# Group schedule of the attention phase: part of the next slot's row-max work moved ahead into the previous group, and scan units paced at two rates

A Trainium2 kernel in raw Bass, reviewed for correctness before it was run.

## The reference

~~~python
import numpy as np
import jax
import jax.numpy as jnp
def _softmax(x, axis=-1):
    return jax.nn.softmax(x, axis=axis)
def _gelu(x):
    return jax.nn.gelu(x, approximate=True)
def _silu(x):
    return jax.nn.silu(x)
def _sigmoid(x):
    return jax.nn.sigmoid(x)
def _layernorm(x, axis=-1, eps=1e-05):
    m = jnp.mean(x, axis=axis, keepdims=True)
    v = jnp.var(x, axis=axis, keepdims=True)
    return (x - m) / jnp.sqrt(v + eps)
def _scatter_add(tgt, idx, src, axis=0):
    return tgt.at[idx].add(src)
def _segment_sum(src, seg, n):
    return jax.ops.segment_sum(src, seg, n)
kernel_name = 'mk_seq_preln_d1_jaxref_r4_46ddff'
def setup_inputs(seed: int=0):
    np.random.seed(seed)
    _w = jnp.asarray
    def _L0_attn_setup():
        import jax, jax.numpy as jnp
        import numpy as np
        B, L, D, H = (1, 512, 256, 16)
        d = D // H
        def _forward(x, Wqkv_w, Wqkv_b, out_w, out_b, W_static, Lambda_raw, Gamma, gate_w1, gate_b1, gate_w2, gate_b2):
            Bb, Ll, Dm = x.shape
            Hh = Gamma.shape[0]
            dd = Dm // Hh
            scale = 1.0 / np.sqrt(dd)
            qkv = (x @ Wqkv_w + Wqkv_b).reshape(Bb, Ll, 3, Hh, dd)
            q = jnp.transpose(qkv[:, :, 0], (0, 2, 1, 3))
            k = jnp.transpose(qkv[:, :, 1], (0, 2, 1, 3))
            v = jnp.transpose(qkv[:, :, 2], (0, 2, 1, 3))
            scores = jnp.einsum('bhid,bhjd->bhij', q, k) * scale
            causal_mask = jnp.triu(jnp.full((Ll, Ll), -10000.0, dtype=scores.dtype), 1)
            attn = jax.nn.softmax(scores + causal_mask, axis=-1)
            y_softmax = jnp.einsum('bhij,bhjd->bhid', attn, v)
            retention = 1.0 - jax.nn.sigmoid(Lambda_raw)
            k_stp = k * scale
            def step(state, inp):
                q_t, k_t, v_t = inp
                hebbian = v_t[..., :, None] * k_t[..., None, :]
                state = retention * state + Gamma * hebbian
                y_t = jnp.einsum('bhij,bhj->bhi', W_static + state, q_t)
                return (state, y_t)
            state0 = jnp.zeros((Bb, Hh, dd, dd), x.dtype)
            qT = jnp.moveaxis(q, 2, 0)
            kT = jnp.moveaxis(k_stp, 2, 0)
            vT = jnp.moveaxis(v, 2, 0)
            _, ys = jax.lax.scan(step, state0, (qT, kT, vT))
            y_stp = jnp.moveaxis(ys, 0, 2)
            g = jax.nn.gelu(x @ gate_w1 + gate_b1, approximate=False)
            alpha = jax.nn.sigmoid(g @ gate_w2 + gate_b2)
            alpha = jnp.transpose(alpha, (0, 2, 1))[..., None]
            y = alpha * y_softmax + (1.0 - alpha) * y_stp
            y = jnp.transpose(y, (0, 2, 1, 3)).reshape(Bb, Ll, Dm)
            return y @ out_w + out_b
        key = jax.random.key(seed)
        ks = jax.random.split(key, 8)
        s = 1.0 / np.sqrt(D)
        return {'x': jax.random.normal(ks[0], (B, L, D), jnp.float32), 'Wqkv_w': jax.random.normal(ks[1], (D, 3 * D), jnp.float32) * s, 'Wqkv_b': jnp.zeros((3 * D,), jnp.float32), 'out_w': jax.random.normal(ks[2], (D, D), jnp.float32) * s, 'out_b': jnp.zeros((D,), jnp.float32), 'W_static': jnp.zeros((H, d, d), jnp.float32), 'Lambda_raw': jax.random.uniform(ks[3], (H, d, d), jnp.float32, -3.0, 3.0), 'Gamma': jax.random.uniform(ks[4], (H, d, d), jnp.float32, -0.5 / np.sqrt(d), 0.5 / np.sqrt(d)), 'gate_w1': jax.random.normal(ks[5], (D, D // 2), jnp.float32) * s, 'gate_b1': jnp.zeros((D // 2,), jnp.float32), 'gate_w2': jax.random.normal(ks[6], (D // 2, H), jnp.float32) * (1.0 / np.sqrt(D // 2)), 'gate_b2': jnp.zeros((H,), jnp.float32)}
    _L0_attn_in = _L0_attn_setup()
    def _L0_ffn_setup():
        import jax, jax.numpy as jnp
        import numpy as np
        FP8_MAX = 448.0
        def quant_fp8(x):
            amax = jnp.max(jnp.abs(x)).astype(jnp.float32)
            scale = jnp.minimum(FP8_MAX / jnp.maximum(amax, 1e-12), FP8_MAX)
            x_fp8 = jnp.clip(x * scale, -FP8_MAX, FP8_MAX).astype(jnp.float8_e4m3fn)
            return (x_fp8, 1.0 / scale)
        key = jax.random.key(seed)
        k1, k2, k3 = jax.random.split(key, 3)
        B, S, IN, OUT = (4, 2048, 256, 256)
        input = jax.random.normal(k1, (B, S, IN), dtype=jnp.float32)
        bound = 1.0 / np.sqrt(IN)
        weight = jax.random.uniform(k2, (OUT, IN), dtype=jnp.float32, minval=-bound, maxval=bound)
        bias = jax.random.uniform(k3, (OUT,), dtype=jnp.float32, minval=-bound, maxval=bound)
        return {'input': input, 'weight': weight, 'bias': bias}
    _L0_ffn_in = _L0_ffn_setup()
    _d = {'L0_attn_x': _L0_attn_in['x'], 'L0_attn_Wqkv_w': _L0_attn_in['Wqkv_w'], 'L0_attn_Wqkv_b': _L0_attn_in['Wqkv_b'], 'L0_attn_out_w': _L0_attn_in['out_w'], 'L0_attn_out_b': _L0_attn_in['out_b'], 'L0_attn_W_static': _L0_attn_in['W_static'], 'L0_attn_Lambda_raw': _L0_attn_in['Lambda_raw'], 'L0_attn_Gamma': _L0_attn_in['Gamma'], 'L0_attn_gate_w1': _L0_attn_in['gate_w1'], 'L0_attn_gate_b1': _L0_attn_in['gate_b1'], 'L0_attn_gate_w2': _L0_attn_in['gate_w2'], 'L0_attn_gate_b2': _L0_attn_in['gate_b2'], 'L0_ffn_weight': _L0_ffn_in['weight'], 'L0_ffn_bias': _L0_ffn_in['bias']}
    _x0 = _d['L0_attn_x']
    _d['L0_attn_x'] = jax.random.normal(jax.random.fold_in(jax.random.key(seed), 1), (1, 4096, 256), dtype=_x0.dtype)
    del _x0
    return _d
def reference(L0_attn_x, L0_attn_Wqkv_w, L0_attn_Wqkv_b, L0_attn_out_w, L0_attn_out_b, L0_attn_W_static, L0_attn_Lambda_raw, L0_attn_Gamma, L0_attn_gate_w1, L0_attn_gate_b1, L0_attn_gate_w2, L0_attn_gate_b2, L0_ffn_weight, L0_ffn_bias):
    def _L0_attn_ref(x, Wqkv_w, Wqkv_b, out_w, out_b, W_static, Lambda_raw, Gamma, gate_w1, gate_b1, gate_w2, gate_b2):
        import jax, jax.numpy as jnp
        import numpy as np
        B, L, D, H = (1, 512, 256, 16)
        d = D // H
        def _forward(x, Wqkv_w, Wqkv_b, out_w, out_b, W_static, Lambda_raw, Gamma, gate_w1, gate_b1, gate_w2, gate_b2):
            Bb, Ll, Dm = x.shape
            Hh = Gamma.shape[0]
            dd = Dm // Hh
            scale = 1.0 / np.sqrt(dd)
            qkv = (x @ Wqkv_w + Wqkv_b).reshape(Bb, Ll, 3, Hh, dd)
            q = jnp.transpose(qkv[:, :, 0], (0, 2, 1, 3))
            k = jnp.transpose(qkv[:, :, 1], (0, 2, 1, 3))
            v = jnp.transpose(qkv[:, :, 2], (0, 2, 1, 3))
            scores = jnp.einsum('bhid,bhjd->bhij', q, k) * scale
            causal_mask = jnp.triu(jnp.full((Ll, Ll), -10000.0, dtype=scores.dtype), 1)
            attn = jax.nn.softmax(scores + causal_mask, axis=-1)
            y_softmax = jnp.einsum('bhij,bhjd->bhid', attn, v)
            retention = 1.0 - jax.nn.sigmoid(Lambda_raw)
            k_stp = k * scale
            def step(state, inp):
                q_t, k_t, v_t = inp
                hebbian = v_t[..., :, None] * k_t[..., None, :]
                state = retention * state + Gamma * hebbian
                y_t = jnp.einsum('bhij,bhj->bhi', W_static + state, q_t)
                return (state, y_t)
            state0 = jnp.zeros((Bb, Hh, dd, dd), x.dtype)
            qT = jnp.moveaxis(q, 2, 0)
            kT = jnp.moveaxis(k_stp, 2, 0)
            vT = jnp.moveaxis(v, 2, 0)
            _, ys = jax.lax.scan(step, state0, (qT, kT, vT))
            y_stp = jnp.moveaxis(ys, 0, 2)
            g = jax.nn.gelu(x @ gate_w1 + gate_b1, approximate=False)
            alpha = jax.nn.sigmoid(g @ gate_w2 + gate_b2)
            alpha = jnp.transpose(alpha, (0, 2, 1))[..., None]
            y = alpha * y_softmax + (1.0 - alpha) * y_stp
            y = jnp.transpose(y, (0, 2, 1, 3)).reshape(Bb, Ll, Dm)
            return y @ out_w + out_b
        return _forward(x, Wqkv_w, Wqkv_b, out_w, out_b, W_static, Lambda_raw, Gamma, gate_w1, gate_b1, gate_w2, gate_b2)
    def _L0_ffn_ref(input, weight, bias):
        import jax, jax.numpy as jnp
        import numpy as np
        FP8_MAX = 448.0
        def quant_fp8(x):
            amax = jnp.max(jnp.abs(x)).astype(jnp.float32)
            scale = jnp.minimum(FP8_MAX / jnp.maximum(amax, 1e-12), FP8_MAX)
            x_fp8 = jnp.clip(x * scale, -FP8_MAX, FP8_MAX).astype(jnp.float8_e4m3fn)
            return (x_fp8, 1.0 / scale)
        prev_shape = input.shape
        x2d = input.reshape(-1, weight.shape[1])
        w_fp8, w_scale = quant_fp8(weight)
        x_fp8, x_scale = quant_fp8(x2d)
        acc = jnp.matmul(x_fp8.astype(jnp.float32), w_fp8.astype(jnp.float32).T)
        out2d = (acc * (x_scale * w_scale) + bias).astype(jnp.bfloat16)
        out = out2d.reshape(*prev_shape[:-1], weight.shape[0]).astype(input.dtype)
        return out
    x = L0_attn_x
    x = x + _L0_attn_ref(_layernorm(x, axis=-1), L0_attn_Wqkv_w, L0_attn_Wqkv_b, L0_attn_out_w, L0_attn_out_b, L0_attn_W_static, L0_attn_Lambda_raw, L0_attn_Gamma, L0_attn_gate_w1, L0_attn_gate_b1, L0_attn_gate_w2, L0_attn_gate_b2)
    x = x + _L0_ffn_ref(_layernorm(x, axis=-1), L0_ffn_weight, L0_ffn_bias)
    return x
_drawn_inputs = setup_inputs
def setup_inputs(seed=0):
    import zlib
    import numpy as np
    out = dict(_drawn_inputs(seed))
    spreads = {'L0_attn_Wqkv_b': (0.0, 0.1),
     'L0_attn_out_b': (0.0, 0.1),
     'L0_attn_W_static': (0.0, 0.1),
     'L0_attn_gate_b1': (0.0, 0.653),
     'L0_attn_gate_b2': (0.0, 0.567)}
    factors = {}
    for name, (base, spread) in spreads.items():
        noise = np.random.default_rng([zlib.crc32(name.encode()), seed]).standard_normal(out[name].shape)
        drawn = base * np.exp(spread * noise) if base else spread * noise
        out[name] = jnp.asarray(drawn.astype(out[name].dtype))
    for name, factor in factors.items():
        out[name] = (out[name] * factor).astype(out[name].dtype)
    return out
~~~

## The kernel before

This version passed the check below.

Parts that the change does not touch are left out, as marked.

~~~python
from contextlib import ExitStack
import concourse.bass as bass
from concourse import mybir
F32 = mybir.dt.float32
BF16 = mybir.dt.bfloat16
I32 = mybir.dt.int32
ALU = mybir.AluOpType
ACT = mybir.ActivationFunctionType
AX = mybir.AxisListType
P = 128
T, D, H = 4096, 256, 16
HD = D // H
CH = 512
NCH = T // CH
TPC = CH // P
NT = T // P
GH = 4
NG = H // GH
HALF = 2
HPH = H // HALF
GATE = D // 2
VW = 32
SPLIT_Q = (0, 0, 1, 1, 0, 2)
SPLIT_K = (0, 1, 0, 1, 2, 0)
KS = len(SPLIT_Q) * HD
KR = KS + 2
SCALE = HD ** -0.5
MASKED = -10000.0 / SCALE
EPS = 1e-5
FP8_MAX = 448.0
FP8_MIN_NORMAL = 2.0 ** -6
ROUND_TO_3_BITS = 1.5 * 2.0 ** 20
EXPONENT_BITS = 0x7F800000
ORDER = (3, 4, 5, 6, 7, 2, 1, 0)
FIRST = ORDER[0] + 1
FIRST_USERS = 2
LONG_END = NCH - FIRST + 1
KEY_TILES = tuple(TPC * (c + 1) for c in ORDER)
TILE_AT = tuple(sum(KEY_TILES[:s]) for s in range(NCH))
TILES = sum(KEY_TILES)
MAXES = tuple(GH * TPC * (c + 1) for c in ORDER)
MAX_AT = tuple(sum(MAXES[:s]) for s in range(NCH))
N_MAX = sum(MAXES)
LEAD = 4
UNITS = 64
BURST = 16
N_BURST = UNITS // BURST
BURST_PARTS = 5
P_SLOTS = 3
S_BANKS = 3
M_BANKS = 3
RING = 4
UNITS_PER_CHUNK = 7
STORES_PER_CHUNK = 16 * (3 + 3 + NG)
LOADS_PER_CHUNK = 16 * (2 + NG)
N_WEIGHTS = 13
PAD = 1024
SHIFTED = 16 * 2
FIRST_USE = ("first", "long", "rest")
LOADS = {
    "k_first": (range(FIRST), TILE_AT[FIRST_USERS], 60 - TILES),
    "q3": ((3,), TILE_AT[1], 66 - TILES),
    "v_first": (range(FIRST), TILE_AT[FIRST_USERS], 72 - TILES),
    "q4": ((4,), TILE_AT[2], 74 - TILES),
    "q5": ((5,), TILE_AT[3], 80 - TILES),
    "q6": ((6,), TILE_AT[4], 92 - TILES),
    "k_long": (range(FIRST, NCH), TILE_AT[LONG_END], 114 - TILES),
    "v_long": (range(FIRST, NCH), TILE_AT[LONG_END], 120 - TILES),
    "q7": ((7,), TILE_AT[LONG_END], 122 - TILES),
    "k_rest": (range(FIRST), TILES, 1),
    "v_rest": (range(FIRST), TILES, 7),
    "q2": ((2,), TILES, 20), "q1": ((1,), TILES, 26), "q0": ((0,), TILES, 32),
}
EARLY = [name for name in LOADS if LOADS[name][2] < 0]
LATER = [name for name in LOADS if LOADS[name][2] >= 0]
def transfers(name):
    return 1 if name[0] == "v" else len(SPLIT_K)
def first_steps():
    loads = [("load", 0, name, n) for name in EARLY for n in range(transfers(name))]
    return loads[:13] + [("load_units", 0, 0)] + loads[13:] \
        + [("max", 0, 0, n) for n in range(MAXES[0])] \
        + [("fold", 0, 0), ("shift_turn", 0, 0), ("shift_split", 0, 0)]
def group_steps(last):
    steps, turns, release = [], [], []
    def leave_bank():
        while release:
            steps.append(release.pop()[1])
    def emit(step, event=True):
        steps.append(step)
        if not event:
            return
        for x in turns + release:
            x[0] -= 1
        if release and release[0][0] <= 0:
            leave_bank()
        if turns and turns[0][0] <= 0 and not release and not bursting:
            _, turn, lag, leave = turns.pop(0)
            steps.append(turn)
            release.append([lag, leave])
    bursting = []
    todo = [(0, s, n) for s in range(1, NCH) for n in range(MAXES[s])]
    deadlines = [(TILE_AT[s] - LEAD, MAX_AT[s] + MAXES[s] - MAXES[0]) for s in range(1, NCH)]
    if not last:
        todo += [(1, 0, n) for n in range(MAXES[0])]
        deadlines.append((TILES - LEAD, N_MAX))
    total = len(todo)
    def max_items(n):
        for _ in range(min(n, len(todo))):
            d, s, i = todo.pop(0)
            emit(("max", d, s, i))
            if i == MAXES[s] - 1:
                emit(("fold", d, s), event=False)
                turns.append([8, ("shift_turn", d, s), 4, ("shift_split", d, s)])
    slots = []
    for b in range(N_BURST):
        slots += [("unit", b * BURST + i) for i in range(BURST)] + [None] * 3 + [("burst", b)]
    slots_total, slots_due = len(slots), 0.0
    pending = None
    for s in range(NCH):
        for kt in range(KEY_TILES[s]):
            t = TILE_AT[s] + kt
            for d, names in ((0, LATER), (1, [] if last else EARLY)):
                for name in names:
                    n = t - LOADS[name][2] - d * TILES
                    if 0 <= n < transfers(name):
                        emit(("load", d, name, n), event=False)
            done = total - len(todo)
            need = max([(m - done) / max(at - t, 1) for at, m in deadlines if m > done], default=0)
            n = min(int(-(-need // 1)), len(todo))
            slots_due += slots_total / (TILES - LEAD)
            while slots and slots_due >= 1:
                slots_due -= 1
                item = slots.pop(0)
                if item and item[0] == "unit":
                    emit(("unit", 0, item[1]), event=False)
                elif item:
                    leave_bank()
                    bursting.append(item)
                    for part in range(BURST_PARTS):
                        steps.append(("burst", 0, item[1], part))
                        if part == BURST_PARTS - 1:
                            bursting.pop()
                        max_items(2)
            done = total - len(todo) - done
            n = max(n - done, 0)
            share = [n * (i + 1) // 5 - n * i // 5 for i in range(5)]
            for h in range(GH):
                emit(("scores", 0, s, kt, h))
                max_items(share[h])
            if pending:
                emit(("values", 0) + pending)
                if pending[1] == KEY_TILES[pending[0]] - 1:
                    emit(("out_evac", 0, pending[0]), event=False)
                    turns.append([6, ("out_turn", 0, pending[0]), 5, ("out_norm", 0, pending[0])])
            pending = (s, kt)
            max_items(share[GH])
    assert not slots and not todo
    emit(("values", 0) + pending)
    emit(("out_evac", 0, NCH - 1), event=False)
    leave_bank()
    for _, turn, _, leave in turns:
        steps += [turn, leave]
    steps += [("out_turn", 0, NCH - 1), ("out_norm", 0, NCH - 1)]
    return steps
def bank_uses(steps):
    uses = [x for x in steps if x[0] in ("shift_turn", "out_turn") or x[0] == "burst" and x[3] == 0]
    return {x[:3]: n for n, x in enumerate(uses)}
FIRST_STEPS, STEPS, LAST_STEPS = first_steps(), group_steps(False), group_steps(True)
BANK_FIRST = bank_uses(FIRST_STEPS)
N_BANK = len(bank_uses(STEPS))
BANK_STEPS = {x: n + len(BANK_FIRST) for x, n in bank_uses(STEPS).items()}
BANK_LAST = {x: n + len(BANK_FIRST) for x, n in bank_uses(LAST_STEPS).items()}
def preln_attention_ffn_kernel(nc, x, wqkv, bqkv, out_w, out_b, w_static, lam, gamma, gate_w1,
                               gate_b1, gate_w2, gate_b2, ffn_wt, ffn_b, out):
    ctx = ExitStack()
    with ctx:
        def sb(name, shape, dt=F32, where=ctx):
            return where.enter_context(nc.sbuf_tensor(name, shape, dt))
        def sem(name):
            return ctx.enter_context(nc.semaphore(name))
        PS = ctx.enter_context(nc.psum_tensor("PS", [P, 8, CH], F32))
        qk_parts = nc.dram_tensor("qk_parts", [3, 2 * D, T], BF16).ap()
        qkv_t = nc.dram_tensor("qkv_t", [3 * D, T], F32).ap()
        v_rows = nc.dram_tensor("v_rows", [NG, P, NT, GH * VW], F32).ap()
        y_soft = nc.dram_tensor("y_soft", [NG, T, GH * HD], F32).ap()
        y_stp_t = nc.dram_tensor("y_stp_t", [HALF, P, PAD + T], F32).ap()
        ident = sb("ident", [P, P])
        ident_bf = sb("ident_bf", [P, P], BF16)
        mask_qk = sb("mask_qk", [P, P], BF16)
        mask_kq = sb("mask_kq", [P, P], BF16)
        same_head = sb("same_head", [P, HPH])
        retention = sb("retention", [P, HALF * HD])
        sum_j = sb("sum_j", [P, HALF, HD, VW])
        static_j = sb("static_j", [P, HALF, P])
        carry = sb("carry", [P, HALF * HD])
        alpha = sb("alpha", [P, NT, H])
        outw_sb = sb("outw_sb", [P, HALF, D])
        outb_sb = sb("outb_sb", [P, D])
        ffnb_sb = sb("ffnb_sb", [P, D])
        wq = sb("wq", [P, HALF, D], BF16)
        w_step = sb("w_step", [P, 1])
        neg_half = sb("neg_half", [P, TPC])
        weights_loaded = sem("weights_loaded")
        beats = sem("beats")
        credits = {}
        def free_sem(name, credit):
            s = sem(name)
            credits[name] = (s, credit)
            return s
        x_loaded = [sem(f"x_loaded{k}") for k in range(2)]
        stored = [free_sem(f"stored{k}", STORES_PER_CHUNK) for k in range(2)]
        stats_done, mv_done, rstd_done = sem("stats_done"), sem("mv_done"), sem("rstd_done")
        var_done, var2 = sem("var_done"), sem("var2")
        xn_ready = free_sem("xn_ready", 2)
        xnt_ready = free_sem("xnt_ready", 4)
        xnt_evac = free_sem("xnt_evac", 2)
        proj_ready = free_sem("proj_ready", 2 * UNITS_PER_CHUNK)
        proj_evac = free_sem("proj_evac", UNITS_PER_CHUNK)
        high_done, rest1_done, mid_done = sem("high_done"), sem("rest1_done"), sem("mid_done")
        low_done = sem("low_done")
        vrow_ready, vrow_evac = sem("vrow_ready"), free_sem("vrow_evac", 2)
        z_ready, z_evac = free_sem("z_ready", 2), free_sem("z_evac", 1)
        dve_setup, act_setup, pool_setup = sem("dve_setup"), sem("act_setup"), sem("pool_setup")
        vaug_ready = sem("vaug_ready")
        loaded = {name: sem(f"{name}_loaded") for name in LOADS}
        max_ready, max_done = sem("max_ready"), free_sem("max_done", M_BANKS)
        folded, shift_turned, shift_high = sem("folded"), sem("shift_turned"), sem("shift_high")
        shift_loaded = [free_sem(f"shift_loaded{k}", SHIFTED) for k in range(2)]
        scores_ready, exp_done = sem("scores_ready"), free_sem("exp_done", S_BANKS)
        values_done = free_sem("values_done", P_SLOTS)
        out_evacuated, out_turned = free_sem("out_evacuated", 1), free_sem("out_turned", 2)
        denom_ready, ones_ready = sem("denom_ready"), sem("ones_ready")
        y_stored = [free_sem(f"y_stored{k}", 16) for k in range(2)]
        bank_free = free_sem("bank_free", 1)
        kq_loaded = [sem(f"kq_loaded{k}") for k in range(2)]
        vexp_loaded = [sem(f"vexp_loaded{k}") for k in range(RING)]
        u_made, scanned = sem("u_made"), free_sem("scanned", 1)
        carried, weighted = sem("carried"), free_sem("weighted", HALF * HD)
        burst_done = free_sem("burst_done", 1)
        stp_stored = [free_sem(f"stp_stored{k}", 16) for k in range(2)]
        soft_loaded = [sem(f"soft_loaded{k}") for k in range(2)]
        stp_turned, diff_made, diff_weighted = sem("stp_turned"), sem("diff_made"), sem("diff_weighted")
        xb_made, y_made, y_turned = sem("xb_made"), free_sem("y_made", 2), sem("y_turned")
        yt_evac, attn_ready, x1_made = free_sem("yt_evac", 2), free_sem("attn_ready", 2), free_sem("x1_made", 2)
        stats2, mv2, rstd2, nmr2 = sem("stats2"), sem("mv2"), sem("rstd2"), sem("nmr2")
        xn2_made, amax_made, amax_all = sem("xn2_made"), sem("amax_made"), sem("amax_all")
        scale_chain, peak_ready = sem("scale_chain"), sem("peak_ready")
        scaled, exponent_done, magic_done = sem("scaled"), sem("exponent_done"), sem("magic_done")
        shifted, rounded, r_turned = sem("shifted"), free_sem("rounded", 2), free_sem("r_turned", 2)
        rt_evac, ffn_ready = free_sem("rt_evac", 2), free_sem("ffn_ready", 2)
        ffn_biased, out_made = free_sem("ffn_biased", 2), free_sem("out_made", 2)
        out_stored = [free_sem(f"out_stored{k}", 16) for k in range(2)]
        with nc.Block() as block:
            @block.gpsimd
            def _(pool):
                for s, n in credits.values():
                    pool.sem_inc(s, n)
        pro = ExitStack()
        with pro:
            wqkv_sb = sb("wqkv_sb", [P, HALF, 3 * D], where=pro)
            bqkv_sb = sb("bqkv_sb", [P, 6], where=pro)
            w1_sb = sb("w1_sb", [P, HALF, GATE], where=pro)
            b1_sb = sb("b1_sb", [P, 1], where=pro)
            w2_sb = sb("w2_sb", [P, H], where=pro)
            b2_sb = sb("b2_sb", [P, H], where=pro)
            lam_sb = sb("lam_sb", [P, HALF * HD], where=pro)
            gamma_sb = sb("gamma_sb", [P, HALF * HD], where=pro)
            wst_sb = sb("wst_sb", [P, HALF * HD], where=pro)
            ffnw_sb = sb("ffnw_sb", [P, HALF * D], where=pro)
            wtmp = sb("wtmp", [P, 3, HALF * D], where=pro)
            wsmall = sb("wsmall", [P, 8], where=pro)
            xin = sb("xin", [P, 2, TPC, D], where=pro)
            xn = sb("xn", [P, 2, TPC, D], where=pro)
            stats = sb("stats", [P, TPC, 6], where=pro)
            mv = sb("mv", [P, TPC, 2], where=pro)
            rstd = sb("rstd", [P, TPC], where=pro)
            var_eps = sb("var_eps", [P, TPC], where=pro)
            xn_t = sb("xn_t", [P, 2, HALF, CH], where=pro)
            proj = sb("proj", [P, 2, 6, CH], where=pro)
            gate_t = sb("gate_t", [P, 2, CH], where=pro)
            parts = sb("parts", [P, 2, 3, 4, CH], BF16, where=pro)
            rest = sb("rest", [P, 2, 4, CH], where=pro)
            vaug = sb("vaug", [P, 2, TPC, H, VW], where=pro)
            z = sb("z", [P, NT, H], where=pro)
            x_tiles = x.rearrange("(t p) n -> p t n", p=P)
            with nc.Block() as block:
                @block.sync
                def _(sp):
                    with sp.Fori(0, NCH // 2) as it:
                        for par in range(2):
                            sp.wait_ge(xn_ready, it * 2 + par + 1)
                            sp.dma_start(xin[:, par], x_tiles[:, bass.ds(it * (2 * TPC) + par * TPC, TPC), :])\
                                .then_inc(x_loaded[par], 16)
                        for par in range(2):
                            rows = bass.ds(it * (2 * CH) + par * CH, CH)
                            sp.wait_ge(proj_evac, it * 14 + par * 7 + 13)
                            for w in range(3):
                                sp.dma_start(qkv_t[w * D:(w + 1) * D, rows].rearrange("(u p) t -> p u t", p=P),
                                             proj[:, par, 2 * w:2 * w + 2, :]).then_inc(stored[par], 16)
                            for n, (made, k) in enumerate([(high_done, 1), (mid_done, 1), (low_done, 1)]):
                                sp.wait_ge(made, it * 2 + par + k)
                                sp.sem_inc(beats, 1)
                                sp.dma_start(qk_parts[n, :, rows].rearrange("(u p) t -> p u t", p=P),
                                             parts[:, par, n, :, :]).then_inc(stored[par], 16)
                            sp.wait_ge(vrow_evac, it * 4 + par * 2 + 4)
                            for g in range(NG):
                                sp.dma_start(
                                    v_rows[g, :, bass.ds(it * (2 * TPC) + par * TPC, TPC), :],
                                    vaug[:, par, :, g * GH:(g + 1) * GH, :].rearrange("p t h v -> p t (h v)"),
                                ).then_inc(stored[par], 16)
                    for par in range(2):
                        sp.wait_ge(stored[par], STORES_PER_CHUNK * (NCH // 2 + 1))
                @block.gpsimd
                def _(pool):
                    pool.memset(ident[:, :], 0.0).then_inc(pool_setup, 1)
                    pool.memset(mask_qk[:, :], 0.0).then_inc(pool_setup, 1)
                    pool.memset(mask_kq[:, :], 0.0).then_inc(pool_setup, 1)
                    pool.memset(same_head[:, :], 1.0).then_inc(pool_setup, 1)
                    pool.wait_ge(pool_setup, 4)
                    pool.affine_select(out=ident[:, :], in_=ident[:, :], compare_op=ALU.not_equal, fill=1.0,
                                       base=0, pattern=[[-1, P]], channel_multiplier=1).then_inc(pool_setup, 1)
                    pool.affine_select(out=mask_qk[:, :], in_=mask_qk[:, :], compare_op=ALU.is_ge, fill=MASKED,
                                       base=0, pattern=[[-1, P]], channel_multiplier=1).then_inc(pool_setup, 1)
                    pool.affine_select(out=mask_kq[:, :], in_=mask_kq[:, :], compare_op=ALU.is_ge, fill=MASKED,
                                       base=0, pattern=[[1, P]], channel_multiplier=-1).then_inc(pool_setup, 1)
                    pool.affine_select(out=same_head[:, :], in_=same_head[:, :], compare_op=ALU.is_ge, fill=0.0,
                                       base=0, pattern=[[-HD, HPH]], channel_multiplier=1).then_inc(pool_setup, 1)
                    pool.wait_ge(pool_setup, 8)
                    pool.affine_select(out=same_head[:, :], in_=same_head[:, :], compare_op=ALU.is_ge, fill=0.0,
                                       base=HD - 1, pattern=[[HD, HPH]], channel_multiplier=-1)\
# ... lines 331 to 344 left out
                    pool.wait_ge(dve_setup, 1)
                    pool.partition_all_reduce(wsmall[:, 1:2], wsmall[:, 0:1], P, bass.bass_isa.ReduceOp.max)\
                        .then_inc(pool_setup, 1)
                @block.tensor
                def _(pe):
                    pe.wait_ge(pool_setup, 10)
                    pe.wait_ge(weights_loaded, 16 * N_WEIGHTS)
                    with pe.Fori(0, NCH // 2) as it:
                        for par in range(2):
# ... lines 354 to 361 left out
                            for u in range(UNITS_PER_CHUNK):
                                pe.wait_ge(proj_evac, it * 14 + par * 7 + (u + 5 if u < 3 else u + 4 if u > 3 else 4))
                                for c in range(HALF):
                                    w = wqkv_sb[:, c, u * P:(u + 1) * P] if u < 6 else w1_sb[:, c, :]
                                    mm = pe.matmul(PS[:, 2 + u % 4, :], w, xn_t[:, par, c, :],
                                                   start=(c == 0), stop=(c == HALF - 1))
# ... lines 368 to 426 left out
                def _(dve):
                    with dve.Fori(0, NCH // 2) as it:
                        for par in range(2):
# ... lines 430 to 454 left out
                            dve.tensor_copy(parts[:, par, 1], rest[:, par]).then_inc(mid_done, 1)
                    dve.tensor_reduce(wsmall[:, 0:1], ffnw_sb[:, :], AX.X, ALU.max, apply_absolute_value=True)\
                        .then_inc(dve_setup, 1)
                    dve.wait_ge(z_evac, NCH + 1)
# ... lines 459 to 489 left out
                    dve.wait_ge(pool_setup, 12)
                    link(dve.tensor_scalar(wsmall[:, 2:3], wsmall[:, 1:2], 1e-12, None, ALU.max))
                    link(dve.reciprocal(wsmall[:, 3:4], wsmall[:, 2:3]))
                    link(dve.tensor_scalar(wsmall[:, 4:5], wsmall[:, 3:4], FP8_MAX, FP8_MAX, ALU.mult, ALU.min))
                    link(dve.reciprocal(w_step[:, :], wsmall[:, 4:5]))
                    link(dve.tensor_scalar(wtmp[:, 0], ffnw_sb[:, :], wsmall[:, 4:5], FP8_MAX, ALU.mult, ALU.min))
                    link(dve.tensor_scalar(wtmp[:, 1].bitcast(I32), wtmp[:, 0].bitcast(I32), EXPONENT_BITS, None,
                                           ALU.bitwise_and))
                    link(dve.tensor_scalar(wtmp[:, 1], wtmp[:, 1], FP8_MIN_NORMAL, ROUND_TO_3_BITS, ALU.max, ALU.mult))
                    link(dve.scalar_tensor_tensor(out=wtmp[:, 2], in0=wtmp[:, 0], scalar=-FP8_MAX, in1=wtmp[:, 1],
                                                  op0=ALU.max, op1=ALU.add))
                    link(dve.tensor_tensor(wq[:, :, :].rearrange("p c n -> p (c n)"), wtmp[:, 2], wtmp[:, 1],
                                           ALU.subtract))
        att = ExitStack()
        with att:
# ... lines 505 to 521 left out
            with nc.Block() as block:
                @block.sync
                def _(sp):
                    targets = {"k_first": K_first, "k_long": K_st, "k_rest": K_st,
                               "v_first": V_first, "v_long": V_g, "v_rest": V_g}
                    def load(group, d, name, n):
                        g = group + (d or 0)
                        chunks, free, _ = LOADS[name]
                        if n == 0 and d == 0:
                            sp.wait_ge(values_done, group * TILES + P_SLOTS)
                            sp.sem_inc(beats, 1)
                        elif n == 0 and d == 1:
                            sp.wait_ge(values_done, group * TILES + (free + P_SLOTS))
                            sp.sem_inc(beats, 1)
                        if name[0] == "v":
# ... lines 537 to 542 left out
                        part, first_row, stack = (SPLIT_Q[n], 0, Q_st[:, chunks[0]]) if name[0] == "q" \
                            else (SPLIT_K[n], D, targets[name][:, :, cols])
                        sp.dma_start(stack[n * HD:(n + 1) * HD],
                                     qk_parts[part, bass.ds(g * (GH * HD) + first_row, GH * HD), cols]
# ... lines 547 to 559 left out
                    def walk(group, steps, bank, last):
                        for step in steps:
# ... lines 562 to 570 left out
                            elif kind == "unit":
# ... lines 572 to 576 left out
                                if not (last and n >= UNITS):
                                    sp.wait_ge(scanned, g * UNITS + s + 1)
                                    load_v_exp(g + n // UNITS, n % UNITS)
                            elif kind == "shift_split":
                                sp.wait_ge(bank_free, group * N_BANK + bank["shift_turn", step[1], s] + 2)
                                for k in range(2):
                                    sp.dma_start(Q_st[KS + k:KS + k + 1, ORDER[s]].rearrange("a h (j t) -> a (h j) t", t=P),
# ... lines 584 to 625 left out
                def _(pe):
                    def max_scores(g, s, n):
# ... lines 628 to 634 left out
                        h, j = hj // TPC, hj % TPC
                        item = MAX_AT[s] + n
                        width = CH if blk < c else (j + 1) * P
                        bank = S_BANKS + item % M_BANKS
                        keys = K_first if s < FIRST_USERS and blk < FIRST else K_st
                        pe.wait_ge(max_done, g * N_MAX + item + 1)
                        mm = pe.matmul(PS[:, bank, 0:width], Q_st[0:KS, c, h, j * P:(j + 1) * P],
                                       keys[0:KS, h, blk * CH:blk * CH + width], start=True, stop=(blk < c))
# ... lines 643 to 646 left out
                    def scores(g, s, kt, h):
                        c = ORDER[s]
                        item = (TILE_AT[s] + kt) * GH + h
                        bank = item % S_BANKS
                        r = max(kt - TPC * c, 0)
                        if kt == 0 and h == 0:
                            pe.wait_ge(shift_loaded[s % 2], g * (SHIFTED * NCH // 2) + SHIFTED * (s // 2 + 2))
                        keys = K_first if s < FIRST_USERS and kt < FIRST * TPC else K_st
                        pe.wait_ge(exp_done, g * GH * TILES + item + 1)
                        mm = pe.matmul(PS[:, bank, 0:CH - r * P], keys[:, h, kt * P:(kt + 1) * P],
                                       Q_st[:, c, h, r * P:CH], start=True, stop=(kt < TPC * c))
# ... lines 658 to 660 left out
                    def values(g, s, kt):
                        c = ORDER[s]
                        tile = TILE_AT[s] + kt
                        r = max(kt - TPC * c, 0)
                        if kt == 0:
                            pe.wait_ge(out_evacuated, g * NCH + s + 1)
                            if s < len(FIRST_USE):
                                pe.wait_ge(loaded["v_" + FIRST_USE[s]], g * 16 + 16)
                        v = V_first if s < FIRST_USERS and kt < FIRST * TPC else V_g
                        pe.wait_ge(exp_done, g * GH * TILES + GH * (tile + 1) + S_BANKS)
                        for h in range(GH):
                            mm = pe.matmul(PS[h * VW:(h + 1) * VW, 6, r * P:CH], v[:, kt, h * VW:(h + 1) * VW],
# ... lines 673 to 675 left out
                    def burst(g, b, part, use):
                        half = b % HALF
                        n_c = HD // TPC
                        if part == 0:
                            pe.wait_ge(weighted, g * UNITS + BURST * (b + 1) + HALF * HD)
                            pe.wait_ge(bank_free, use + 1)
                            for q in range(n_c):
                                pe.matmul(PS[q * VW:(q + 1) * VW, 7, :], static_j[:, half, q * VW:(q + 1) * VW],
                                          q_rows[:, b % 2], start=True, stop=False)
                        else:
                            k = part - 1
                            for q in range(n_c):
# ... lines 688 to 692 left out
                    def walk(group, steps, bank):
                        for step in steps:
                            kind, g, s = step[0], group + step[1], step[2]
                            if kind == "max":
                                max_scores(g, s, step[3])
                            elif kind == "scores":
# ... lines 699 to 701 left out
                            elif kind == "burst":
                                use = group * N_BANK + bank["burst", step[1], s]
                                burst(g, s, step[3], use)
                            elif kind == "shift_turn":
                                pe.wait_ge(folded, g * NCH + s + 1)
                                pe.wait_ge(bank_free, group * N_BANK + bank[step] + 1)
# ... lines 708 to 722 left out
                def _(act):
                    def walk(g, steps):
                        for step in steps:
                            kind, s = step[0], step[2]
                            if kind == "scores":
                                tile, h = TILE_AT[s] + step[3], step[4]
                                r = max(step[3] - TPC * ORDER[s], 0)
                                if h == 0:
                                    act.wait_ge(values_done, g * TILES + tile + 1)
                                item = tile * GH + h
                                act.wait_ge(scores_ready, g * GH * TILES + item + 1)
                                act.activation(probs[:, tile % P_SLOTS, h, 0:CH - r * P], PS[:, item % S_BANKS, 0:CH - r * P],
                                               ACT.Exp, scale=SCALE).then_inc(exp_done, 1)
                            elif kind == "out_evac":
                                act.wait_ge(values_done, g * TILES + TILE_AT[s] + KEY_TILES[s] + P_SLOTS)
                                act.wait_ge(out_turned, g * NCH + s + 1)
                                act.activation(o_t[:, s % 2], PS[:, 6, :], ACT.Identity).then_inc(out_evacuated, 1)
# ... lines 740 to 751 left out
                def _(dve):
                    def walk(group, steps):
                        for step in steps:
                            kind, g, s = step[0], group + step[1], step[2]
                            if kind == "max":
                                c, n = ORDER[s], step[3]
                                hj, blk = n // (c + 1), n % (c + 1)
                                item = MAX_AT[s] + n
                                width = CH if blk < c else (hj % TPC + 1) * P
                                dve.wait_ge(max_ready, g * N_MAX + item + 1)
                                dve.tensor_reduce(pmax[:, s % 2, hj, blk:blk + 1], PS[:, S_BANKS + item % M_BANKS, 0:width], AX.X,
                                                  ALU.max).then_inc(max_done, 1)
                            elif kind == "fold":
                                dve.wait_ge(max_done, g * N_MAX + MAX_AT[s] + MAXES[s] + M_BANKS)
                                dve.tensor_reduce(neg_max[:, s % 2, :], pmax[:, s % 2, :, 0:ORDER[s] + 1], AX.X, ALU.max,
                                                  negate=True).then_inc(folded, 1)
                            elif kind == "shift_split":
                                dve.wait_ge(shift_turned, g * NCH + s + 1)
                                dve.wait_ge(shift_loaded[s % 2], g * (SHIFTED * NCH // 2) + SHIFTED * (s // 2 + 1))
# ... lines 771 to 801 left out
        with fin:
# ... lines 803 to 829 left out
            with nc.Block() as block:
# ... lines 831 to 848 left out
                def _(pool):
# ... lines 850 to 865 left out
                    pool.wait_ge(peak_ready, 1)
                    pool.partition_all_reduce(small[:, 1:2], small[:, 0:1], P, bass.bass_isa.ReduceOp.max)\
                        .then_inc(amax_all, 1)
                    with pool.Fori(0, NCH // 2) as it:
# ... lines 870 to 948 left out
                def _(dve):
                    with dve.Fori(0, NCH // 2) as it:
# ... lines 951 to 993 left out
                        for par in range(2):
                            dve.wait_ge(xn2_made, it * 2 + par + 1)
                            dve.tensor_reduce(amax[:, bass.ds(it * 2 + par, 1)],
                                              xn2[:, tiles(it, par), :].rearrange("p j n -> p (j n)"), AX.X, ALU.max,
                                              apply_absolute_value=True).then_inc(amax_made, 1)
                    dve.wait_ge(amax_made, NCH)
                    dve.tensor_reduce(small[:, 0:1], amax[:, :], AX.X, ALU.max).then_inc(peak_ready, 1)
                    n_scale = 0
                    def link(ins):
# ... lines 1003 to 1006 left out
                    dve.wait_ge(amax_all, 1)
                    link(dve.tensor_scalar(small[:, 2:3], small[:, 1:2], 1e-12, None, ALU.max))
                    link(dve.reciprocal(small[:, 3:4], small[:, 2:3]))
                    link(dve.tensor_scalar(small[:, 4:5], small[:, 3:4], FP8_MAX, FP8_MAX, ALU.mult, ALU.min))
                    link(dve.reciprocal(small[:, 5:6], small[:, 4:5]))
                    link(dve.tensor_tensor(small[:, 6:7], small[:, 5:6], w_step[:, :], ALU.mult))
                    with dve.Fori(0, NCH // 2) as it:
                        for par in range(2):
# ... lines 1015 to 1021 left out
                            dve.wait_ge(exponent_done, n1)
                            dve.tensor_scalar(magic[:, par], magic[:, par], FP8_MIN_NORMAL, ROUND_TO_3_BITS, ALU.max,
                                              ALU.mult).then_inc(magic_done, 1)
                            dve.wait_ge(magic_done, n1)
                            dve.scalar_tensor_tensor(out=moved[:, par], in0=scl[:, par], scalar=-FP8_MAX, in1=magic[:, par],
                                                     op0=ALU.max, op1=ALU.add).then_inc(shifted, 1)
                        for par in range(2):
                            dve.wait_ge(ffn_ready, it * 2 + par + 3)
# ... lines 1030 to 1035 left out
def kernel(L0_attn_x, L0_attn_Wqkv_w, L0_attn_Wqkv_b, L0_attn_out_w, L0_attn_out_b, L0_attn_W_static,
# ... lines 1037 to 1061 left out
    args = {n: nc.dram_tensor(n, a.shape, F32, kind="ExternalInput").ap() for n, a in inputs.items()}
    out = nc.dram_tensor("out", [T, D], F32, kind="ExternalOutput").ap()
# ... lines 1064 to 1067 left out
~~~

## The change

The row-max work for the second query chunk delays the start of each group. The first `AHEAD = 48` of those max items therefore move to the end of the previous group, or to the opening steps for group 0, and the deadlines shift to match. Scan-unit slots are issued at 0.45 per tile while the vector engine is busy with maxes (`t < BUSY_TILES`) and faster afterwards. The aim is to even out engine load without changing any result.

~~~diff
--- before.py
+++ after.py
@@ -40,16 +40,18 @@
 TILES = sum(KEY_TILES)
 MAXES = tuple(GH * TPC * (c + 1) for c in ORDER)
 MAX_AT = tuple(sum(MAXES[:s]) for s in range(NCH))
 N_MAX = sum(MAXES)
+AHEAD = 48
 LEAD = 4
 UNITS = 64
 BURST = 16
 N_BURST = UNITS // BURST
 BURST_PARTS = 5
 P_SLOTS = 3
 S_BANKS = 3
 M_BANKS = 3
+BUSY_TILES, BUSY_SLOTS = TILE_AT[4], 0.45
 RING = 4
 UNITS_PER_CHUNK = 7
 STORES_PER_CHUNK = 16 * (3 + 3 + NG)
 LOADS_PER_CHUNK = 16 * (2 + NG)
@@ -78,9 +80,9 @@
 def first_steps():
     loads = [("load", 0, name, n) for name in EARLY for n in range(transfers(name))]
     return loads[:13] + [("load_units", 0, 0)] + loads[13:] \
         + [("max", 0, 0, n) for n in range(MAXES[0])] \
-        + [("fold", 0, 0), ("shift_turn", 0, 0), ("shift_split", 0, 0)]
+        + [("fold", 0, 0), ("shift_turn", 0, 0)] + [("max", 0, 1, n) for n in range(AHEAD)] + [("shift_split", 0, 0)]
 def group_steps(last):
     steps, turns, release = [], [], []
     def leave_bank():
         while release:
@@ -97,13 +99,13 @@
             _, turn, lag, leave = turns.pop(0)
             steps.append(turn)
             release.append([lag, leave])
     bursting = []
-    todo = [(0, s, n) for s in range(1, NCH) for n in range(MAXES[s])]
-    deadlines = [(TILE_AT[s] - LEAD, MAX_AT[s] + MAXES[s] - MAXES[0]) for s in range(1, NCH)]
+    todo = [(0, s, n) for s in range(1, NCH) for n in range(MAXES[s])][AHEAD:]
+    deadlines = [(TILE_AT[s] - LEAD, MAX_AT[s] + MAXES[s] - MAXES[0] - AHEAD) for s in range(1, NCH)]
     if not last:
-        todo += [(1, 0, n) for n in range(MAXES[0])]
-        deadlines.append((TILES - LEAD, N_MAX))
+        todo += [(1, 0, n) for n in range(MAXES[0])] + [(1, 1, n) for n in range(AHEAD)]
+        deadlines += [(TILES - LEAD, N_MAX - AHEAD), (TILES, N_MAX)]
     total = len(todo)
     def max_items(n):
         for _ in range(min(n, len(todo))):
             d, s, i = todo.pop(0)
@@ -126,9 +128,9 @@
                         emit(("load", d, name, n), event=False)
             done = total - len(todo)
             need = max([(m - done) / max(at - t, 1) for at, m in deadlines if m > done], default=0)
             n = min(int(-(-need // 1)), len(todo))
-            slots_due += slots_total / (TILES - LEAD)
+            slots_due += BUSY_SLOTS if t < BUSY_TILES else (slots_total - BUSY_SLOTS * BUSY_TILES) / (TILES - LEAD - BUSY_TILES)
             while slots and slots_due >= 1:
                 slots_due -= 1
                 item = slots.pop(0)
                 if item and item[0] == "unit":
~~~

## The check

The check is the build for the chip, then a run in the instruction-level simulator with its race detector on. The run must end, and the outputs must be finite and agree with the reference within bounds. The ways it can end:

A. it passes
B. a data race: two accesses to the same memory (SBUF, PSUM or DRAM) that nothing orders, a PSUM bank conflict among them
C. a semaphore race: a wait that different increments can meet, or an increment or clear that is not ordered with a wait and can change what the wait sees
D. deadlock or hang: instructions wait on each other for ever, whether the build finds the cycle, the simulator stops, or the run times out
E. NaN or inf turns up in an output or on the way
F. wrong values: finite, but they differ from the reference by more than the check allows
G. a read of memory that was never written or still holds another tile's data, or an access out of bounds
H. the build refuses the kernel: no space, an operand or instruction that the hardware rules do not allow, or a check of the builder such as low-precision accumulation
I. the chip stops the program with an error

## The review, before the run

**Constants.** `TILE_AT` = 0, 16, 36, 60, 88, 120, 132, 140 and `TILES` = 144. `MAX_AT` = 0, 64, 144, 240, 352, 480, 528, 560 and `N_MAX` = 576. There are 80 slots.

**Found safe**
- Max items: the opening steps issue items 0..111 and the group resumes at 112. The non-last list has 576 entries and the last has 464. Order, and banks by `item % M_BANKS`, are unchanged.
- Deadlines: `(TILES, N_MAX)` drains `todo` by t=143, and the last group ends at (136, 464). Both asserts hold.
- `pmax`: the (1,1) items write parity 1 after the fold of s=7, with 64 items between. That is the old order.
- Operands of (1,1): q4 and k_first reload from t=74 and t=60. k_long reloads once tile 119 is finished, before these items at about t=126.
- Opening steps: PE issues `shift_turn` and then 48 maxes. DVE does the maxes and then `shift_split`. There is no cycle.
- Shift rows for s=5: the maxes reach 416 near t=93, so that `shift_split` precedes t=114 on the sync queue.
- Numerics are unchanged.

**Least trusted: sync queue order around k_long.** `"k_long": (..., TILE_AT[LONG_END], 114 - TILES)` puts the next group's load at t=114. It waits for `values_done >= group * TILES + (free + P_SLOTS)` with free = 120, so values of tile 119 must be done. PE issues those at t=120, after the four scores of tile 120. Until then the in-order sync queue issues nothing later, including v_exp loads.

At unit step s, sync waits for `scanned >= g * UNITS + s + 1`. With one credit, units 0..s-1 are then finished. A ring of four can therefore be filled no further than unit s+3.

Old pace, 4/7 slot per tile:
- Unit 52 falls at t=113, so units through 55 are loaded.
- Units 53..56 fall inside t=114..120, and unit 56 arrives only at t=120.
- About three maxes are paced there, with two before the values. PE can run `M_BANKS` = 3 ahead of DVE, so it reaches values(119) and frees sync. The margin was thin.

New pace, (80 - 39.6)/52 = 0.777 per tile from t=88:
- Cumulative slots are 59.8 after t=113 and 65.2 after t=120.
- Sync's last unit step before the block is unit 47 (t=109), so v_exp is loaded through unit 50.
- Burst 2 lands at t=114, after the k_long wait. Units 48, 49, 50, 51 and 52 land at t=115, 116, 118, 119 and 120.
- Unit 51 at t=119 needs data that sync loads at step 48, behind the k_long wait. DVE stops there if it scans the units, as the DVE-load pacing suggests.

**Max items after that point.** Maxes done are 160 at t=32, 400 at t=89, 444 at t=100, 486 at t=114 and 496 at t=115. The need at t=119 and t=120 is 3 per tile, and `share` becomes 0,1,0,1,1. After unit 51, PE meets max a and b, values(118), max c, then max d and e, and only then values(119).

Items a, b and c use the three bank credits. Item d waits at `pe.wait_ge(max_done, g * N_MAX + item + 1)` for DVE to finish a.

**The cycle.** DVE waits at unit 51 for v_exp. Sync waits at k_long for values(119). PE waits at max d for DVE. This closes in group 0. The last group has no such load.

**Not visible.** The unit code on DVE and Pool and the exact look-ahead `n` are left out. A look-ahead of s+2 would already have hung the old version. A look-ahead of s+4 could overwrite a live ring slot. So s+3 fits the visible wait. If DVE did not wait on units, the cycle would not close.

Chances: A 0.17, B 0.04, C 0.02, D 0.72, E 0.01, F 0.02, G 0.01, H 0.01, I 0.00
Forecast: D

## The result

The version deadlocked.

~~~text
DeadlockException: Deadlock detected!
simulate(): machine quiescent with 11 timeline(s) still parked — deadlock:
  core 0 I-14415: parked on SemWait { wait: SyncWait { sync_type: semaphore, id: 149, ant_name: Some("scores_ready"), wait_mode: sem_ge_reg, wait_value: None, wait_reg: Some("Activation_tmp_14412") }, receive_overhead_ns: 8 }
  core 0 I-14417: parked on DeviceAcquire { device: Engine { engine: Activation, component: WAIT_STAGE }, role: OTHER, parts: DeviceParts { mask: 65535, mode: 0 } }
  core 0 I-1598: parked on SemWait { wait: SyncWait { sync_type: semaphore, id: 151, ant_name: Some("values_done"), wait_mode: sem_ge_reg, wait_value: None, wait_reg: Some("SP_tmp_1595") }, receive_overhead_ns: 0 }
  core 0 I-18868: parked on SemWait { wait: SyncWait { sync_type: semaphore, id: 165, ant_name: Some("u_made"), wait_mode: sem_ge_reg, wait_value: None, wait_reg: Some("DVE_tmp_18865") }, receive_overhead_ns: 11 }
  core 0 I-2569: parked on SemWait { wait: SyncWait { sync_type: semaphore, id: 164, ant_name: Some("vexp_loaded3"), wait_mode: sem_ge_reg, wait_value: None, wait_reg: Some("Pool_tmp_2539") }, receive_overhead_ns: 35 }
  core 0 I-2571: parked on DeviceAcquire { device: Engine { engine: Pool, component: WAIT_STAGE }, role: OTHER, parts: DeviceParts { mask: 65535, mode: 0 } }
  core 0 I-7946: parked on DeviceAcquire { device: Engine { engine: PE, component: WAIT_STAGE }, role: OTHER, parts: DeviceParts { mask: 65535, mode: 0 } }
  core 0 I-7946: parked on SemWait { wait: SyncWait { sync_type: semaphore, id: 143, ant_name: Some("max_done"), wait_mode: sem_ge_reg, wait_value: None, wait_reg: Some("PE_tmp_7943") }, receive_overhead_ns: 29 }
  core 0 I-7947: parked on DeviceAcquire { device: Engine { engine: PE, component: WAIT_STAGE }, role: OTHER, parts: DeviceParts { mask: 65535, mode: 0 } }
  core 0 I-7949: parked on DeviceAcquire { device: Engine { engine: PE, component: WAIT_STAGE }, role: OTHER, parts: DeviceParts { mask: 65535, mode: 0 } }
  Core 0: SP waits for PE, PE waits for DVE, DVE waits for PL, PL waits for SP.
  The program has branches, so an instruction said to be still to come may never run.
  Core 0: SP is stuck at I-1598 (EventSemaphore, just before kernel.py:547): values_done (Sem151) is 122 and must be >= 123. PE I-3057 (Matmult, kernel.py:674) adds 1 on each pass of its loop, and PE is stuck in that loop at I-7946; 287 more instructions would add to it.
[cut]
~~~

## The repair

A later version passed the same check. Against the failing version:

~~~diff
--- before.py
+++ after.py
@@ -60,21 +60,21 @@
 SHIFTED = 16 * 2
 FIRST_USE = ("first", "long", "rest")
 LOADS = {
     "k_first": (range(FIRST), TILE_AT[FIRST_USERS], 60 - TILES),
     "q3": ((3,), TILE_AT[1], 66 - TILES),
     "v_first": (range(FIRST), TILE_AT[FIRST_USERS], 72 - TILES),
     "q4": ((4,), TILE_AT[2], 74 - TILES),
     "q5": ((5,), TILE_AT[3], 80 - TILES),
     "q6": ((6,), TILE_AT[4], 92 - TILES),
-    "k_long": (range(FIRST, NCH), TILE_AT[LONG_END], 114 - TILES),
-    "v_long": (range(FIRST, NCH), TILE_AT[LONG_END], 120 - TILES),
-    "q7": ((7,), TILE_AT[LONG_END], 122 - TILES),
+    "k_long": (range(FIRST, NCH), TILE_AT[LONG_END], 122 - TILES),
+    "v_long": (range(FIRST, NCH), TILE_AT[LONG_END], 128 - TILES),
+    "q7": ((7,), TILE_AT[LONG_END], 130 - TILES),
     "k_rest": (range(FIRST), TILES, 1),
     "v_rest": (range(FIRST), TILES, 7),
     "q2": ((2,), TILES, 20), "q1": ((1,), TILES, 26), "q0": ((0,), TILES, 32),
 }
 EARLY = [name for name in LOADS if LOADS[name][2] < 0]
 LATER = [name for name in LOADS if LOADS[name][2] >= 0]
 def transfers(name):
     return 1 if name[0] == "v" else len(SPLIT_K)
 def first_steps():
~~~

## Why

SP, PE, Activation and DVE visibly walk one step list (Pool's code is left out). In it, the next group's `k_long` load is placed at t=114 (`"k_long": (range(FIRST, NCH), TILE_AT[LONG_END], 114 - TILES)`), but it waits for tile 119. `TILE_AT[LONG_END]` is 120, so `sp.wait_ge(values_done, group * TILES + (free + P_SLOTS))` asks for 123 in group 0. The tool prints "122 and must be >= 123". Three of those counts are credits, so the values of tiles 0..118 are finished.

PE issues the values one tile late, so values(119) stands at t=120, after the four scores of tile 120. The wait therefore stands six tiles before its holder in the list. SP issues nothing later until then, v_exp loads included. The placement is old; the earlier version passed with it.

The change sets the new unit pace: 0.45 slot per tile to t=87, then 40.4/52 = 0.777.
- 59 slots are spent by t=113. Burst 2 falls at t=114, and units 48 to 52 at t=115, 116, 118, 119 and 120.
- SP's last unit step before t=114 is unit 47. With a look-ahead of three it has loaded v_exp through unit 50. Unit 51 is loaded at step 48 (t=115), behind the `k_long` wait.

The ring, in code order:
- SP waits at t=114 for values(119) at t=120, held by PE.
- From unit 51 (t=119), PE meets maxes a and b, values(118), max c, then max d and e, then values(119). Max d waits for `max_done`; `M_BANKS` = 3, so a must be reduced first.
- DVE's reduce of a follows unit 51 in its order, and DVE is parked on `u_made`.
- Pool makes u and is parked on `vexp_loaded3`. 51 % 4 = 3 fits unit 51.
- Pool's data is behind SP's wait.

That is the tool's line: "SP waits for PE, PE waits for DVE, DVE waits for PL, PL waits for SP." Activation, parked on `scores_ready`, is only a follower.

At the old 80/140 per tile, unit 52 came at t=113. v_exp was then loaded through unit 55, and the first unit without data, 56, came at t=120. Only about two maxes lay between it and values(119), within the three credits.

**Repair.** Moving `k_long` to 122 cures the fault. The wait now stands after values(119) in the list, and SP has already passed the unit steps of t=115 to t=121. PE can reach values(119) without anything behind the wait, whatever the unit pace. It does not merely silence the check.

The move of `v_long` from 120 to 128 keeps it behind the six `k_long` transfers, which now run from t=122 to t=127. At 120 it also stood before values(119), but by that point SP has passed unit step 51 and holds v_exp through unit 54, so it would not close this ring (not run). `q7` at 122 was already after its holder; 130 only keeps the spacing. By the same count, `k_long` at 116 would already break this ring, as unit step 48 is at t=115 (not run).

**Not settled.** The tool text prints no value for `max_done`, `u_made` or `vexp_loaded3`, so unit 51 and max d come from the schedule. The look-ahead of three is inferred from the `scanned` wait and the ring of four, and the `unit % RING` indexing is assumed; `vexp_loaded3` fits both but proves neither. Whether `AHEAD` without the new pace would pass was not run.

## On a chip

It would hang on a chip too, because the same in-order queues would wait on the same semaphores. This rests on the code and on the Trainium skill's page "Debugging Trainium Hangs", which lists unsatisfiable semaphore waits among the usual causes of a kernel-level hang; such an execute ends in a timeout.

## The review in hindsight

The forecast was right. The deciding step was to place the `k_long` wait (t=114) and its holder, values(119) (t=120), in the one step list, then recount the units under the new pace: "sync loads at step 48, behind the k_long wait". Counting the three max credits against the maxes before values(119) closed the ring, and running the same count at the old pace explained why the earlier version had passed.

There is one small inaccuracy. The review wrote "DVE waits at unit 51 for v_exp" and drew a ring of three engines. The tool shows four: Pool waits for v_exp and DVE waits for Pool through `u_made`. The code that says so is in lines left out, and the review marked it as not visible, so the conclusion did not suffer. The inferred look-ahead of three fits `vexp_loaded3`.

The review named only `k_long`. It did not say that `v_long` at 120 also stood before values(119), which the `LOADS` table shows; that entry does not close this ring by the count.

## What to carry to other kernels

When a change alters the pace of one stream in a schedule shared by several engines, recheck every blocking wait on an in-order queue: find its place in the list and the place of the step that satisfies it. If the wait comes first, count what lies behind it on that queue and whether any engine needs that before the holder can run, using real ring depths and credits. A placement that passes only because other work happens to be far enough ahead can be broken by a change of pace. Putting the wait after its holder removes that dependence; then check that nothing on its queue ahead of the delayed load waits for the steps that need its data.
